# A change to a kernel

A Trainium2 kernel in Tile. Each change is traced through the code before it is run; then its result is given, and at the end why.

## The inputs

From the reference program:

~~~python
kernel_name = 'mk_macaron_d1_jaxref_r4_257eb4'
_drawn_inputs = setup_inputs
def setup_inputs(seed: int=0):
    np.random.seed(seed)
    _w = jnp.asarray
    def _L0_attn_setup():
        import jax, jax.numpy as jnp
        import numpy as np
        MASK_VAL = -1000000000.0
        D_MODEL = 256
        N_HEADS = 16
        key = jax.random.key(seed)
        ks = jax.random.split(key, 7)
        b, n, d = (2, 512, D_MODEL)
        def xavier(k, shape):
            fan_in, fan_out = (shape[1], shape[0])
            lim = float(np.sqrt(6.0 / (fan_in + fan_out)))
            return jax.random.uniform(k, shape, jnp.float32, -lim, lim)
        return {'x': jax.random.normal(ks[0], (b, n, d), jnp.float32), 'Wq': xavier(ks[1], (d, d)), 'bq': jnp.zeros((d,), jnp.float32), 'Wkv': xavier(ks[2], (2 * d, d)), 'bkv': jnp.zeros((2 * d,), jnp.float32), 'Wo': xavier(ks[3], (d, d)), 'bo': jnp.zeros((d,), jnp.float32)}
    _L0_attn_in = _L0_attn_setup()
    def _L0_ffn_setup():
        import jax, jax.numpy as jnp
        import numpy as np
        CAPACITY_FACTOR = 1.25
        key = jax.random.key(seed)
        ks = jax.random.split(key, 6)
        B, S, H, E = (4, 1024, 256, 8)
        scale = 1.0 / np.sqrt(H)
        return {'tokens': jax.random.normal(ks[0], (B, S, H), dtype=jnp.float32), 'gate_w': jax.random.normal(ks[1], (E, H), dtype=jnp.float32) * scale, 'w1': jax.random.normal(ks[2], (E, H, H), dtype=jnp.float32) * scale, 'b1': jax.random.normal(ks[3], (E, H), dtype=jnp.float32) * 0.01, 'w2': jax.random.normal(ks[4], (E, H, H), dtype=jnp.float32) * scale, 'b2': jax.random.normal(ks[5], (E, H), dtype=jnp.float32) * 0.01}
    _L0_ffn_in = _L0_ffn_setup()
    _d = {'L0_attn_x': _L0_attn_in['x'], 'L0_attn_Wq': _L0_attn_in['Wq'], 'L0_attn_bq': _L0_attn_in['bq'], 'L0_attn_Wkv': _L0_attn_in['Wkv'], 'L0_attn_bkv': _L0_attn_in['bkv'], 'L0_attn_Wo': _L0_attn_in['Wo'], 'L0_attn_bo': _L0_attn_in['bo'], 'L0_ffn_gate_w': _L0_ffn_in['gate_w'], 'L0_ffn_w1': _L0_ffn_in['w1'], 'L0_ffn_b1': _L0_ffn_in['b1'], 'L0_ffn_w2': _L0_ffn_in['w2'], 'L0_ffn_b2': _L0_ffn_in['b2']}
    _x0 = _d['L0_attn_x']
    _d['L0_attn_x'] = jax.random.normal(jax.random.fold_in(jax.random.key(seed), 1), (8, 1024, 256), dtype=_x0.dtype)
    del _x0
    return _d
def setup_inputs(seed=0):
    import zlib
    import numpy as np
    out = dict(_drawn_inputs(seed))
    spreads = {'L0_attn_bq': (0.0, 0.8), 'L0_attn_bkv': (0.0, 0.1), 'L0_attn_bo': (0.0, 0.1)}
    factors = {}
    for name, (base, spread) in spreads.items():
        noise = np.random.default_rng([zlib.crc32(name.encode()), seed]).standard_normal(out[name].shape)
        drawn = base * np.exp(spread * noise) if base else spread * noise
        out[name] = jnp.asarray(drawn.astype(out[name].dtype))
    for name, factor in factors.items():
        out[name] = (out[name] * factor).astype(out[name].dtype)
    return out
~~~

## The kernel

This version passes the check below. Parts that the changes do not touch are left out, as marked.

~~~python
from collections import deque
from contextlib import ExitStack
from types import SimpleNamespace
import concourse.bass as bass
import concourse.tile as tile
from concourse import mybir
from concourse.masks import make_causal_mask, make_identity, make_upper_triangular
from concourse._compat import with_exitstack
F32 = mybir.dt.float32
F32R = mybir.dt.float32r
BF16 = mybir.dt.bfloat16
I32 = mybir.dt.int32
AF = mybir.ActivationFunctionType
ALU = mybir.AluOpType
AX = mybir.AxisListType
PSUM = bass.MemoryType.PSUM
DRAM = bass.MemoryType.DRAM
P = 128
EPS = 1e-5
MASK = -1e30
LOWEST = -3e38
# ... lines 22 to 39 left out
):
# ... lines 41 to 54 left out
    on = SimpleNamespace(tensor=nc.tensor, vector=nc.vector, scalar=nc.scalar, gpsimd=nc.gpsimd, sync=nc.sync)
    NOSYNC = mybir.DependencyInfo(mybir.DependencyClass.NoSync, mybir.DependencyReason.DATA)
    const = ctx.enter_context(tc.tile_pool(name="const", bufs=1))
# ... lines 58 to 67 left out
    def ffn_banks(stack, what):
        for tag, bufs in (("wide", 2), ("acc", 2), ("mm", 2)):
            banks[tag] = stack.enter_context(tc.tile_pool(name=f"ps_{tag}_{what}", bufs=bufs, space=PSUM))
# ... lines 71 to 83 left out
    nc.gpsimd.iota(iota_e, pattern=[[1, E]], base=0, channel_multiplier=0, allow_small_or_imprecise_dtypes=True)
    eye = const.tile([P, 2, P], BF16, name="eye")
    above = const.tile([P, 2, P], BF16, name="above")
    for t, op, fill in ((eye, ALU.not_equal, 1.0), (above, ALU.is_ge, MASK)):
        nc.gpsimd.memset(t, 0.0)
        for h in range(2):
            for c in range(2):
                part = t[64 * h : 64 * h + 64, c, :]
                nc.gpsimd.affine_select(
                    out=part, in_=part, pattern=[[-1, P]], compare_op=op, fill=fill, base=64 * c, channel_multiplier=1
                )
    takes = []
    for pr in range(2):
        rows = const.tile([P, 1], F32, name=f"rows{pr}")
        nc.gpsimd.memset(rows, 0.0)
        for k in range(2):
            for h in range(2):
                nc.gpsimd.affine_select(
                    out=rows, in_=rows, pattern=[[0, 1]], compare_op=ALU.not_equal, fill=1.0,
                    base=-(64 * h + 2 * pr + k), channel_multiplier=1,
                )
        take_m = const.tile([P, P], F32R, name=f"take{pr}")
        nc.vector.tensor_copy(take_m, rows.to_broadcast([P, P]))
        takes.append(take_m)
# ... lines 108 to 119 left out
    def weights(pool, bank, transpose, matmul):
# ... lines 121 to 132 left out
        on.vector.tensor_scalar(bqT, bqT, QSCALE, None, ALU.mult)
# ... lines 134 to 208 left out
    def ln_apply(dst, xb, j, mv, r):
        on.vector.tensor_scalar(dst, xb[:, j, :], mv[:, j, 0:1], r, ALU.subtract, ALU.mult)
    def choose(rp, tag, n, lg):
        def new(name, shape=(P, n, E), dt=F32):
            return rp.tile(list(shape), dt, tag=f"{name}{n}", name=f"{name}_{tag}")
        def over_e(a):
            return a.unsqueeze(2).to_broadcast([P, n, E])
        mx = new("mx", (P, n))
        on.vector.tensor_reduce(mx, lg, AX.X, ALU.max)
        lc = new("lc")
        on.vector.tensor_tensor(lc, lg, over_e(mx), ALU.subtract)
        prob = new("prob")
        on.scalar.activation(prob, lc, AF.Exp)
        sm = new("sm", (P, n))
        on.vector.tensor_reduce(sm, prob, AX.X, ALU.add)
        on.vector.reciprocal(sm, sm)
        on.vector.tensor_tensor(prob, prob, over_e(sm), ALU.mult)
        yield
        key = new("key")
        on.vector.tensor_scalar(key, prob, TINY, 1.0, ALU.is_ge, ALU.subtract)
        on.vector.scalar_tensor_tensor(key, key, 1e30, lc, ALU.mult, ALU.min)
        ohs = []
        for k in range(2):
            best = new("best", (P, n))
            on.vector.tensor_reduce(best, key, AX.X, ALU.max)
            cand = new("cand")
            on.vector.tensor_tensor(cand, key, over_e(best), ALU.is_equal)
            on.vector.scalar_tensor_tensor(
                cand, cand, -100.0, iota_e.unsqueeze(1).to_broadcast([P, n, E]), ALU.mult, ALU.add
            )
            first = new("first", (P, n))
            on.vector.tensor_reduce(first, cand, AX.X, ALU.min)
            oh = new(f"oh{k}")
            on.vector.tensor_tensor(oh, cand, over_e(first), ALU.is_equal)
            if k == 0:
                on.vector.scalar_tensor_tensor(key, oh, -1e32, key, ALU.mult, ALU.add)
            ohs.append(oh)
# ... lines 246 to 249 left out
    def run(steps):
        while True:
            try:
                next(steps)
# ... lines 254 to 259 left out
    def any_kept(layer, tally, ps):
# ... lines 261 to 264 left out
        nc.vector.tensor_reduce(counts, ps[:, : TB * E].rearrange("p (t e) -> p e t", e=E), AX.X, ALU.add)
        nc.vector.tensor_scalar(counts, counts, float(CAP), None, ALU.is_le)
        some = route.tile([P, 1], F32, tag=f"some{layer}", name=f"some{layer}")
        nc.vector.tensor_reduce(some, counts, AX.X, ALU.max)
# ... lines 269 to 273 left out
    def routing(layer, logits, wts, slots, idx):
        with tc.tile_pool(name=f"rt{layer}", bufs=1) as rp:
            def new(name, shape=(P, NT, E), dt=F32, bufs=None):
                return rp.tile(list(shape), dt, tag=name, name=f"{name}_{layer}", bufs=bufs)
# ... lines 278 to 282 left out
            def iota(name, n, step=1, channel=0):
                t = new(name, (P, n))
                nc.gpsimd.iota(
                    t, pattern=[[step, n]], base=0, channel_multiplier=channel, allow_small_or_imprecise_dtypes=True
# ... lines 287 to 290 left out
            flat = both.rearrange("p t e -> p (t e)")
            pb = mm(f"pb{layer}")
            nc.tensor.matmul(pb, lhsT=before, rhs=flat, start=True, stop=True)
            pt = mm(f"ptot{layer}")
            nc.tensor.matmul(pt, lhsT=ones, rhs=flat, start=True, stop=True)
# ... lines 296 to 301 left out
            nc.vector.tensor_tensor_scan(
# ... lines 303 to 306 left out
                ALU.mult,
# ... lines 308 to 310 left out
            nc.vector.tensor_tensor(pos, incl, tot, ALU.subtract)
# ... lines 312 to 317 left out
            nc.vector.scalar_tensor_tensor(prob, prob, 0.5, over_t(kept), ALU.mult, ALU.mult)
            for k in range(2):
                pick = new("pick", bufs=2)
                nc.vector.tensor_tensor(pick, ohs[k], slot, ALU.mult)
                pick1 = new("pick1", (P, NT), bufs=2)
                nc.vector.tensor_reduce(pick1, pick, AX.X, ALU.add)
                nc.vector.tensor_copy(slots[k], pick1)
                pick = new("pick", bufs=2)
                nc.vector.tensor_tensor(pick, ohs[k], prob, ALU.mult)
                nc.vector.tensor_reduce(wts[k], pick, AX.X, ALU.add)
# ... lines 328 to 338 left out
            nc.vector.tensor_tensor(
                mt, both.rearrange("p t e -> p e t"), tok.unsqueeze(1).to_broadcast([P, E, NT]), ALU.mult
# ... lines 341 to 344 left out
            for e in range(E):
# ... lines 346 to 352 left out
                nc.gpsimd.tensor_tensor(
                    oh_hi, oh_hi, mt[:, e, :].unsqueeze(2).to_broadcast([P, NT, ST]), ALU.mult
# ... lines 355 to 378 left out
    def experts(layer, w1T, w2T, b1T, xn_d, y_d, idx):
        with tc.tile_pool(name=f"ex{layer}", bufs=2) as ep:
# ... lines 381 to 385 left out
            for e in range(E):
                for s0 in range(0, ST, 4):
                    n = min(4, ST - s0)
                    w = n * P
                    tag = f"{layer}_{e}_{s0}"
                    xgT = ep.tile([P, DC, 512], F32, tag="xgT", name=f"xgT{tag}")
                    for j in range(0, n, 2):
                        pt = mm(f"ptx{tag}_{j}")
                        for i in range(2):
                            s = s0 + j + i
                            xg = ep.tile([P, D], F32, tag="xg", name=f"xg{layer}_{e}_{s}", bufs=8)
# ... lines 397 to 425 left out
                    for j in range(0, n, 2):
                        py = acc(f"py{tag}_{j}")
# ... lines 428 to 446 left out
    def gather_rows(what, t, pool, y_d, slots):
        rows = []
        for k in range(2):
            yg = pool.tile([P, D], F32, tag="yg", name=f"yg{what}_{t}_{k}", bufs=6)
# ... lines 451 to 457 left out
            rows.append(yg)
        return rows
    def add_rows(rows, t, xj, wts):
        for k in range(2):
            nc.vector.scalar_tensor_tensor(xj, rows[k], wts[k][:, t : t + 1], xj, ALU.mult, ALU.add)
    def feed_forward(layer, logits, src, dst):
        stack = ExitStack()
        with stack:
            ffn_banks(stack, f"ffn{layer}")
            wpool = stack.enter_context(tc.tile_pool(name=f"wexp{layer}", bufs=1))
            wts = [wpool.tile([P, NT], F32, name=f"wt{k}_{layer}") for k in range(2)]
            slots = [wpool.tile([P, NT], I32, name=f"slot{k}_{layer}") for k in range(2)]
# ... lines 470 to 480 left out
            for b in range(B):
                xb = x_tile(b, src[b], f"n{layer}")
                st, mv = ln_tiles(f"n{layer}_{b}")
                for j in range(TB):
                    ln_stats(xb, j, st, mv)
                rstd = ln_rstd(mv, f"n{layer}_{b}")[1]
                for j in range(TB):
                    xn = norm.tile([P, D], F32, tag="xn", name=f"xn_n{layer}_{b}_{j}", bufs=4)
# ... lines 489 to 499 left out
    def attention(run_no, src, dst, gate0, logits, tally):
        NU = B * NG
        VW = HD + 1
        FILLS = 3
        stack = ExitStack()
        with stack:
            ps_pair = stack.enter_context(tc.tile_pool(name=f"ps_pair{run_no}", bufs=3, space=PSUM))
            ps_sum = stack.enter_context(tc.tile_pool(name=f"ps_sum{run_no}", bufs=1, space=PSUM))
            ps_bank = stack.enter_context(tc.tile_pool(name=f"ps_bank{run_no}", bufs=1, space=PSUM))
            fixed = stack.enter_context(tc.tile_pool(name=f"fixed{run_no}", bufs=1))
            ap = stack.enter_context(tc.tile_pool(name=f"attn{run_no}", bufs=2))
            ap_route = stack.enter_context(tc.tile_pool(name=f"attn_route{run_no}", bufs=1))
            passing = stack.enter_context(tc.tile_pool(name=f"passing{run_no}", bufs=2, space=DRAM))
            last = {}
            class Lane:
                def __init__(self, engine, what):
                    self.engine, self.what = engine, what
                def __getattr__(self, op):
                    call = getattr(self.engine, op)
                    def pinned(*args, **kwargs):
                        i = call(*args, **kwargs)
                        if self.what in last:
                            tc.add_manual_dep(i.ins, last[self.what], NOSYNC, reason="the source's order")
                        last[self.what] = i.ins.name
                        return i
                    return pinned
            for what in ("tensor", "vector", "scalar", "gpsimd", "sync"):
                setattr(on, what, Lane(getattr(nc, what), what))
            def pair(name):
                return ps_pair.tile([P, 2, 512], F32, tag="pair", name=name)
            spare = [True, 0]
            def bank(name):
                if spare[0]:
                    spare[1] += 1
                    if spare[1] % 2:
                        return ps_sum.tile([P, 512], F32, tag="sum", name=name)
                return ps_bank.tile([P, 512], F32, tag="bank", name=name)
            def matmul(out, lhsT, rhs, start=True, stop=True):
                on.tensor.matmul(out, lhsT=lhsT, rhs=rhs, start=start, stop=stop)
            def transpose(out, in_, n=P):
                on.tensor.transpose(out, in_, ident[:n, :n])
            def product(out, lhsT, rhs, start=True, stop=True):
                for r in range(0, P, 32):
                    matmul(out[r : r + 32], lhsT[:, r : r + 32], rhs, start, stop)
            xbs, xnTs, xns, lns, bases, ons = {}, {}, {}, {}, {}, {}
# ... lines 545 to 550 stand in the diff
                n = TB // 2
                for j in range(0, TB, n):
                    on.sync.dma_start(
                        out=xbs[b][:, j : j + n], in_=src[b, j * P : (j + n) * P].rearrange("(j p) d -> p j d", p=P)
                    )
                    yield 10
            def normed(b, jj):
                mv, ve, rstd = lns[b]
                for j in (2 * jj, 2 * jj + 1):
                    xn = xns[b, j] = norm.tile([P, D], F32, tag="xn", name=f"xn_a{b}_{j}", bufs=4)
                    ln_apply(xn, xbs[b], j, mv, rstd[:, j : j + 1])
                if b:
                    biased(b, jj)
            def biased(b, jj):
                part = xbs[b][:, 2 * jj : 2 * jj + 2, :]
                on.gpsimd.tensor_tensor(part, part, bo_all.unsqueeze(1).to_broadcast([P, 2, D]), ALU.add)
            def biased_late(b):
                for jj in range(TB // 2):
                    biased(b, jj)
                    yield
            def prepare(b):
                st, mv = ln_tiles(f"a{b}", "a")
                for j in range(TB):
                    ln_stats(xbs[b], j, st, mv)
                    yield
                lns[b] = (mv,) + ln_rstd(mv, f"a{b}", "a")
                yield
                normed(b, 0)
                yield
                normed(b, 1)
                yield
            def enter(b):
                xnT = xnTs[b] = ap.tile([P, DC, S], F32, tag="xnT", name=f"xnT{b}", bufs=1)
                for jj in range(TB // 2):
                    pt = bank(f"pta{b}_{jj}")
                    for i in range(2):
                        xn = xns.pop((b, 2 * jj + i))
# ... lines 588 to 599 left out
            def project(b, gp):
                xnT = xnTs[b]
                parts = parts_d[b, gp] = passing.tile([2, 8, 4, HD, S], F32, tag=f"parts{gp}", name=f"parts{b}_{gp}")
                for s0 in range(0, S, 512):
                    for t, (wT, bT, scale) in enumerate(((wqT, bqT, QSCALE), (wkT, bkT, 1.0))):
                        pq = bank(f"pq{b}_{gp}_{s0}_{t}")
                        for o in (0, 256):
                            for c in range(DC):
                                product(
                                    pq[:, o : o + 256],
                                    wT[:, c, gp * P : (gp + 1) * P],
# ... lines 611 to 616 left out
                        whole = ap.tile([P, 512], F32, tag="whole", name=f"whole{b}_{gp}_{s0}_{t}")
                        high = ap.tile([P, 512], F32R, tag="high", name=f"high{b}_{gp}_{s0}_{t}", bufs=3)
                        low = ap.tile([P, 512], F32R, tag="low", name=f"low{b}_{gp}_{s0}_{t}", bufs=3)
                        on.scalar.activation(whole, pq, AF.Identity, bias=bT[:, gp : gp + 1], scale=scale)
                        on.scalar.copy(high, whole)
                        on.gpsimd.tensor_tensor(low.bitcast(F32), whole, high.bitcast(F32), ALU.subtract)
                        for c in range(4):
                            part = (high, low)[c // 2 if t else c % 2]
                            on.sync.dma_start(out=parts[t, :, c, :, s0 : s0 + 512], in_=part.bitcast(F32))
                        yield
            def fetch(u, s0=0, w=S, lag=8):
                b, g = divmod(u, NG)
                gp, k = divmod(g, 2)
                for pr in range(2):
                    for t in range(2):
                        h = 4 * k + 2 * pr
                        on.sync.dma_start(
                            out=qks[u % 3][:, t, pr, s0 : s0 + w].bitcast(F32),
                            in_=parts_d[b, gp][t, h : h + 2].rearrange("h c d s -> (h c d) s")[:, s0 : s0 + w],
                        )
                        yield lag
            def values_of(b):
                xb, xnT = xbs[b], xnTs[b]
                lg = (
                    gate0[0][:, b * TB : (b + 1) * TB, :]
                    if gate0 is not None
                    else ap_route.tile([P, TB, E], F32, tag="lg", name=f"lg{b}")
                )
                for j in range(TB):
                    pv = bank(f"pv{b}_{j}")
                    for c in range(DC):
                        product(
                            pv[:, : D + E],
                            xnT[:, c, j * P : (j + 1) * P],
                            wvT[:, c, :],
                            start=(c == 0),
                            stop=(c == DC - 1),
                        )
                        if c + 1 < DC:
                            yield
                    on.scalar.copy(
                        vaugs[b % 2][:, j, : NH * VW].rearrange("p (h r) -> p h r", r=VW)[:, :, :HD],
                        pv[:, :D].rearrange("p (h r) -> p h r", r=HD),
                    )
                    on.scalar.copy(lg[:, j, :], pv[:, D : D + E])
                    yield
                mv, ve, rstd = lns.pop(b)
                base = bases[b] = ap_route.tile([P, TB, E], F32, tag="base", name=f"base{b}", bufs=3)
                scaled = ap_route.tile([P, TB, E], F32, tag="scaled", name=f"scaled{b}")
                def over_e(a):
                    return a.unsqueeze(2).to_broadcast([P, TB, E])
                def over_t(a):
                    return a.unsqueeze(1).to_broadcast([P, TB, E])
                std = norm.tile([P, TB], F32, tag="std", name=f"std{b}")
                on.gpsimd.tensor_tensor(std, ve, rstd, ALU.mult)
                on.gpsimd.tensor_tensor(base, over_e(mv[:, :, 0]), over_t(gate_sum), ALU.mult)
                on.gpsimd.tensor_tensor(scaled, lg, over_e(std), ALU.mult)
                on.gpsimd.tensor_tensor(base, base, scaled, ALU.add)
                on.gpsimd.tensor_tensor(base, base, over_t(gate_off), ALU.add)
            def gate_first(b):
                if gate0 is not None:
                    lg = gate0[0][:, b * TB : (b + 1) * TB, :]
                    both = (yield from choose(ap_route, f"f{b}", TB, lg))[2]
# ... lines 680 to 729 stand in the diff
                    for h in range(2):
                        on.sync.dma_start(
                            out=negs[u % 2][hf][64 * h : 64 * h + 4].bitcast(F32), in_=rows[4 * h : 4 * h + 4]
# ... lines 733 to 784 stand in the diff
                    for h in range(4):
                        r = 32 * h
                        v0 = (4 * g + h) * VW
# ... lines 788 to 798 stand in the diff
                        on.scalar.copy(att, pav.pop(hf))
                        if u + 1 == NU:
                            last_rows(b, hf, att)
                            return
                        on.sync.dma_start(
# ... lines 804 to 815 stand in the diff
                    ons[b] = ap.tile([P, DC, S], F32, tag="on", name=f"on{b}", bufs=1)
                s = slice(512 * hf, 512 * hf + 512)
# ... lines 818 to 824 stand in the diff
                on.vector.reciprocal(few[:m], few[:m])
                yield lags[1]
# ... lines 827 to 833 stand in the diff
                yield 1
            def last_rows(b, hf, att):
                work.append(turned_rows(b, hf, att))
                work.append(leave(b, range(4 * hf, 4 * hf + 4)))
            def turned_rows(b, hf, att):
                po = bank(f"po{hf}")
                for j in range(4):
                    transpose(po[:, j * P : (j + 1) * P], att[:, j * P : (j + 1) * P])
                rs = ap.tile([P, 4, 4], F32, tag="last_rs", name=f"last_rs{hf}")
                heads = po.rearrange("p (j h r) -> p j h r", h=4, r=32)
                on.vector.reciprocal(rs, heads[:, :, :, HD])
                rows = last_on[0]
                on.vector.tensor_tensor(
                    rows[:, :, P // 2 :].rearrange("p j (h r) -> p j h r", r=HD),
                    heads[:, :, :, :HD],
                    rs.unsqueeze(3).to_broadcast([P, 4, 4, HD]),
                    ALU.mult,
                )
                yield
                pt = bank(f"pot{hf}")
                for j in range(4):
                    transpose(pt[:, j * P : (j + 1) * P], rows[:, j, :])
                on.scalar.copy(ons[b][P // 2 :, DC - 1, 512 * hf : 512 * hf + 512], pt[P // 2 :])
                yield
            gate_lns = {}
            def leave(b, tiles=range(TB)):
                xb = xbs[b]
                if b not in gate_lns:
                    gate_lns[b] = ln_tiles(f"g{b}", "g")
                st, mv = gate_lns[b]
                lg = logits[:, b * TB : (b + 1) * TB, :]
                for j in tiles:
                    px = bank(f"px{b}_{j}")
# ... lines 867 to 883 left out
                    if j + 1 == TB:
# ... lines 885 to 887 left out
                        xbs.pop(b)
                        bases.pop(b)
                        ons.pop(b)
                    yield
            def regate(b):
                st, mv = gate_lns.pop(b)
# ... lines 894 to 897 left out
                on.gpsimd.tensor_tensor(
# ... lines 899 to 901 left out
                    ALU.mult,
                )
                on.gpsimd.tensor_tensor(lg, lg, mean, ALU.subtract)
                on.gpsimd.tensor_tensor(lg, lg, rstd.unsqueeze(2).to_broadcast([P, TB, E]), ALU.mult)
                yield
                yield
                both = (yield from choose(ap_route, f"g{b}", TB, lg))[2]
                on.vector.tensor_tensor(tally, tally, both, ALU.add)
            def drain(work):
                for _ in work:
                    pass
            def take(works):
                while works:
                    try:
                        next(works[0])
                        return
                    except StopIteration:
                        works.popleft()
            drain(read(0))
            turning = weights(ap, bank, transpose, matmul) if gate0 is not None else iter(())
            next(turning, None)
            next(turning, None)
            drain(prepare(0))
            entering = enter(0)
            next(entering)
            next(entering)
            projecting = project(0, 0)
            for _ in range(8):
                next(projecting)
            drain(fetch(0, 0, 512))
            drain(entering)
            drain(projecting)
            drain(fetch(0, 512, 512))
            for pair_of in negs:
                for t in pair_of:
# ... lines 937 to 942 stand in the diff
            side = deque([iter([None] * 12), biased_late(0), prepare(1)])
            timed = []
            behind = [0.0]
            last_on = []
            def gap(rate):
                n = 0
                most = 2 if len(owed) > 2 else 1
                while owed and n < most and owed[0][0] <= count[0]:
                    owed.popleft()[1]()
                    n += 1
                behind[0] += rate
                while behind[0] >= 1:
# ... lines 955 to 961 stand in the diff
                        lag = next(entry[1], None)
# ... lines 963 to 980 stand in the diff
                            work.append(leave(b - 1))
# ... lines 982 to 988 stand in the diff
                elif g == 2:
                    if b + 2 < B:
                        start(read(b + 2), 30)
# ... lines 992 to 998 stand in the diff
                    if b + 1 < B:
                        start(divide(b, 0, 0), 8)
                        start(divide(b, 0, 1), 20)
# ... lines 1002 to 1011 stand in the diff
                    start(fetch(2, lag=5), 26)
                elif u >= 0 and u + 2 < NU:
                    start(fetch(u + 2), 8)
                ms, settle = m_steps(u + 1) if u + 1 < NU else (None, None)
# ... lines 1016 to 1023 stand in the diff
                            continue
                        due()
                        steps[k]()
# ... lines 1027 to 1034 stand in the diff
                    while side:
                        drain(side.popleft())
            while owed:
                owed.popleft()[1]()
            for entry in timed:
                drain(entry[1])
            spare[0] = True
            while work:
                drain(work.popleft())
            drain(regate(B - 1))
            for what in ("tensor", "vector", "scalar", "gpsimd", "sync"):
                setattr(on, what, getattr(nc, what))
    logits = [route.tile([P, NT, E], F32, name=f"logits{k}") for k in range(2)]
    tallies = [tally_tile("0"), tally_tile("1")]
    attention(0, x, out, (logits[0], tallies[0]), logits[1], tallies[1])
    def kept_at_all(layer, tally):
        with ExitStack() as stack:
            ffn_banks(stack, f"count{layer}")
            return any_kept(layer, tally, acc(f"cnt{layer}"))
    somes = [kept_at_all(f"{k}", tallies[k]) for k in range(2)]
    either = route.tile([P, 1], F32, name="either")
    nc.vector.tensor_tensor(either, somes[0], somes[1], ALU.max)
    with tc.If(flag(either, "either") > 0):
        with tc.If(flag(somes[0], "0") > 0):
            feed_forward(0, logits[0], x, xw_d)
            tally = tally_tile("1b")
            attention(1, xw_d, out, None, logits[1], tally)
            nc.vector.tensor_copy(somes[1], kept_at_all("1b", tally))
        with tc.If(flag(somes[1], "1") > 0):
            feed_forward(1, logits[1], out, out)
_INS = [
# ... lines 1066 to 1078 left out
def kernel(**inputs):
# ... lines 1080 to 1086 left out
    for name in _INS:
        a = _np.ascontiguousarray(inputs[name])
        arrays[f"in_{name}_dram"] = a
        args.append(
            nc.dram_tensor(f"in_{name}_dram", a.shape, _mybir.dt.from_np(a.dtype), kind="ExternalInput").ap()
        )
    shape = arrays["in_L0_attn_x_dram"].shape
    args.append(nc.dram_tensor("out_0_dram", shape, F32, kind="ExternalOutput").ap())
# ... lines 1095 to 1098 left out
~~~

## The check

Each version is built for the chip and then run in the instruction-level simulator with its race detector on. The run must end, and the outputs must be finite and agree with the reference within bounds. A version can fail by a data race, a semaphore race, a deadlock, NaN or inf, wrong values, a read of memory that it has not written, or a refusal by the build. The simulator fills memory that was never written with NaN and refuses most reads of bytes that still belong to an earlier tile. Tile gives a tile its slot at its first write; tiles of one tag take their slots in the order in which the code first writes them, while other ready work may be reordered; a deadlock over slots is found when the kernel is built.

## Change 1, to the kernel above

~~~diff
--- before.py
+++ after.py
@@ -545,6 +545,9 @@
             sums_d, parts_d, invs = {}, {}, {}
             qks = [fixed.tile([P, 2, 2, S], F32R, name=f"qk{run_no}_{k}") for k in range(3)]
             negs = [[fixed.tile([P, 512], F32R, name=f"neg{run_no}_{k}_{hf}") for hf in range(2)] for k in range(2)]
+            mx_tiles = [
+                [fixed.tile([P, 2, 2, 4, 4], F32, name=f"mx{run_no}_{k}_{hf}") for hf in range(2)] for k in range(3)
+            ]
             vaugs = [fixed.tile([P, TB, NH * VW + 32 - VW], F32, name=f"vaug{run_no}_{k}") for k in range(2)]
             def read(b):
                 xbs[b] = xpool.tile([P, TB, D], F32, tag="x", name=f"x_a{run_no}_{b}")
@@ -680,50 +683,69 @@
                     on.vector.tensor_tensor(gate0[1], gate0[1], both, ALU.add)
             def m_steps(u):
                 q, k = qks[u % 3][:, 0], qks[u % 3][:, 1]
-                mxs = {}
-                def fill(ib, j0, pr):
-                    hf, i = divmod(ib, 4)
-                    w = min(512, (ib + 1) * P - j0)
-                    last_part = j0 + w == (ib + 1) * P
-                    sm = pair(f"sm{u}_{ib}_{j0}_{pr}")
-                    for h in range(2):
-                        r = 64 * h
-                        matmul(
-                            sm[:, h, :w],
-                            q[r : r + 64, pr, ib * P : (ib + 1) * P],
-                            k[r : r + 64, pr, j0 : j0 + w],
-                            start=True,
-                            stop=not last_part,
-                        )
-                    if last_part:
-                        for c in range(2):
-                            for h in range(2):
-                                r = 64 * h
-                                matmul(
-                                    sm[:, h, w - P : w],
-                                    eye[r : r + 64, c, :],
-                                    above[r : r + 64, c, :],
-                                    start=False,
-                                    stop=(c == 1),
-                                )
-                    if hf not in mxs:
-                        mxs[hf] = ap.tile([P, 2, 2, 2, 4], F32, tag="mx", name=f"mx{u}_{hf}", bufs=3)
-                    on.vector.tensor_reduce(mxs[hf][:, j0 // 512, :, pr, i], sm[:, :, :w], AX.X, ALU.max)
-                todo = [(ib, 0) for ib in (3, 2, 1, 0)]
-                todo += [(ib, 0) for ib in (4, 5, 6, 7)] + [(ib, 512) for ib in (7, 6, 5, 4)]
-                steps = [lambda ib=ib, j0=j0, pr=pr: fill(ib, j0, pr) for ib, j0 in todo for pr in range(2)]
+                def fill(hf, pieces):
+                    sm = pair("sm{}_{}_{}_{}".format(u, *pieces[0][:3]))
+                    for ib, j0, pr, at in pieces:
+                        w = min(512, (ib + 1) * P - j0)
+                        last_part = j0 + w == (ib + 1) * P
+                        for h in range(2):
+                            r = 64 * h
+                            matmul(
+                                sm[:, h, at : at + w],
+                                q[r : r + 64, pr, ib * P : (ib + 1) * P],
+                                k[r : r + 64, pr, j0 : j0 + w],
+                                start=True,
+                                stop=not last_part,
+                            )
+                        if last_part:
+                            for c in range(2):
+                                for h in range(2):
+                                    r = 64 * h
+                                    matmul(
+                                        sm[:, h, at + w - P : at + w],
+                                        eye[r : r + 64, c, :],
+                                        above[r : r + 64, c, :],
+                                        start=False,
+                                        stop=(c == 1),
+                                    )
+                    mx = mx_tiles[u % 3][hf]
+                    ib, j0, pr, at = pieces[0]
+                    own = j0 == 512 * hf
+                    if len(pieces) == 1:
+                        g = (0, 2, 1, 3)[ib % 4]
+                        out, in_ = mx[:, :, pr, g, (0 if own else (0, 1, 3, 1)[ib % 4])], sm
+                    elif pieces[1][2] == pr:
+                        flat = mx[:, :, pr].rearrange("p h g s -> p h (g s)")
+                        out, in_ = flat[:, :, 3:7], sm.rearrange("p h (n w) -> p h n w", w=P)
+                    else:
+                        out, in_ = mx[:, :, :, 2, 0], sm.rearrange("p h (n w) -> p h n w", w=2 * P)
+                    on.vector.tensor_reduce(out, in_, AX.X, ALU.max)
+                todo = []
+                for hf in range(2):
+                    i = 4 * hf
+                    todo += [(hf, [(ib, 0, pr, 0)]) for ib in range(i, i + 4) if hf for pr in range(2)]
+                    j0 = 512 * hf
+                    todo += [(hf, [(i + 3, j0, pr, 0)]) for pr in range(2)]
+                    todo += [(hf, [(i, j0, pr, 0), (i + 2, j0, pr, P)]) for pr in range(2)]
+                    todo += [(hf, [(i + 1, j0, 0, 0), (i + 1, j0, 1, 2 * P)])]
+                steps = [lambda a=a: fill(*a) for a in todo]
                 def settle(hf):
-                    mx = mxs[hf]
-                    if hf:
-                        on.vector.tensor_tensor(mx[:, 0], mx[:, 0], mx[:, 1], ALU.max)
-                    neg = ap.tile([P, 2, 2, 2, 4], F32R, tag="mneg", name=f"mneg{u}_{hf}")
-                    high, low = neg[:, :, :, 0, :], neg[:, :, :, 1, :]
-                    on.vector.tensor_scalar(high, mx[:, 0], -1.0, None, ALU.mult)
+                    mx = ap.tile([P, 4, 2, 2], F32, tag="mxr", name=f"mxr{u}_{hf}")
+                    on.vector.tensor_reduce(
+                        mx.rearrange("p x b a -> p x a b"),
+                        mx_tiles[u % 3][hf].rearrange("p h r (a b) s -> p (h r) a b s", a=2),
+                        AX.X,
+                        ALU.max,
+                    )
+                    mx = mx.rearrange("p x b a -> p x (b a)")
+                    neg = ap.tile([P, 4, 2, 4], F32R, tag="mneg", name=f"mneg{u}_{hf}")
+                    high, low = neg[:, :, 0], neg[:, :, 1]
+                    on.vector.tensor_scalar(high, mx, -1.0, None, ALU.mult)
                     on.vector.scalar_tensor_tensor(
-                        low.bitcast(F32), mx[:, 0], -1.0, high.bitcast(F32), ALU.mult, ALU.subtract
+                        low.bitcast(F32), mx, -1.0, high.bitcast(F32), ALU.mult, ALU.subtract
                     )
                     side = ap.tile([P, 32], F32, tag="mside", name=f"mside{u}_{hf}")
-                    on.vector.transpose(side, neg.bitcast(F32).rearrange("p a b c d -> p (a b c d)"))
+                    on.vector.transpose(side, neg.bitcast(F32).rearrange("p x c i -> p (x c i)"))
                     rows = passing.tile([8, 512], F32, tag="rows", name=f"rows{u}_{hf}")
                     on.sync.dma_start(out=rows.rearrange("c (i s q) -> s c i q", i=4, s=4), in_=side)
                     yield 6
@@ -733,52 +755,69 @@
                         )
                 return steps, settle
             owed = deque()
+            after = {}
             count = [0]
             def e_steps(u):
                 b, g = divmod(u, NG)
                 q, k = qks[u % 3][:, 0], qks[u % 3][:, 1]
                 pav = {}
-                def fill(hf, jb, pr, pTs):
-                    off = max(0, jb - 4 * hf) * P
-                    w = 512 - off
-                    sc = pair(f"sc{u}_{hf}_{jb}_{pr}")
-                    q0 = hf * 512 + off
-                    for h in range(2):
-                        r = 64 * h
-                        matmul(
-                            sc[:, h, :w],
-                            k[r : r + 64, pr, jb * P : (jb + 1) * P],
-                            q[r : r + 64, pr, q0 : q0 + w],
-                            start=True,
-                            stop=False,
-                        )
-                    for h in range(2):
-                        r = 64 * h
-                        matmul(
-                            sc[:, h, :w],
-                            takes[pr][r : r + 64, :],
-                            negs[u % 2][hf][r : r + 64, off:],
-                            start=False,
-                            stop=True,
-                        )
-                    pT = pTs[pr] = ap.tile([P, 2, 512], F32, tag="pT", name=f"pT{u}_{hf}_{jb}_{pr}", bufs=6)
-                    on.scalar.activation(pT[:, :, :w], sc[:, :, :w], AF.Exp)
-                    if jb >= 4 * hf:
+                def fill(hf, pieces, pTs):
+                    sc = pair("sc{}_{}_{}_{}".format(u, hf, *pieces[0][:2]))
+                    i = 4 * hf
+                    for jb, pr, at in pieces:
+                        off = max(0, jb - i) * P
+                        w = 512 - off
+                        q0 = hf * 512 + off
+                        for h in range(2):
+                            r = 64 * h
+                            matmul(
+                                sc[:, h, at : at + w],
+                                k[r : r + 64, pr, jb * P : (jb + 1) * P],
+                                q[r : r + 64, pr, q0 : q0 + w],
+                                start=True,
+                                stop=False,
+                            )
+                        for h in range(2):
+                            r = 64 * h
+                            matmul(
+                                sc[:, h, at : at + w],
+                                takes[pr][r : r + 64, :],
+                                negs[u % 2][hf][r : r + 64, off:],
+                                start=False,
+                                stop=True,
+                            )
+                    pT = ap.tile([P, 2, 512], F32, tag="pT", name="pT{}_{}_{}_{}".format(u, hf, *pieces[0][:2]), bufs=6)
+                    on.scalar.activation(pT, sc, AF.Exp)
+                    jb, pr, _ = pieces[0]
+                    if jb >= i:
+                        if len(pieces) == 1:
+                            part, n = pT[:, :, :P], [[0, 2], [1, P]]
+                        elif pieces[1][1] == pr:
+                            part, n = pT[:, :, : 2 * P].rearrange("p h (n w) -> p h n w", w=P), [[0, 2], [0, 2], [1, P]]
+                        else:
+                            part = pT.rearrange("p h (n w) -> p h n w", w=2 * P)[:, :, :, :P]
+                            n = [[0, 2], [0, 2], [1, P]]
                         on.gpsimd.affine_select(
-                            out=pT[:, :, :P],
-                            in_=pT[:, :, :P],
-                            pattern=[[0, 2], [1, P]],
+                            out=part,
+                            in_=part,
+                            pattern=n,
                             compare_op=ALU.is_ge,
                             fill=0.0,
                             base=0,
                             channel_multiplier=-1,
                         )
-                    if pr == 1:
+                    for jb, pr, at in pieces:
+                        got = pTs.setdefault(jb, {})
+                        got[pr] = (pT, at)
+                        if len(got) < 2:
+                            continue
+                        w = 512 - max(0, jb - i) * P
                         cuts = [(0, w)] if w <= 256 or jb == 0 else [(0, w // 2), (w // 2, w)]
                         for n, cut in enumerate(cuts):
-                            end = n + 1 == len(cuts)
-                            owed.append((count[0] + (5 if jb >= 4 * hf else 3), lambda cut=cut, end=end: values(hf, jb, pTs, cut, end)))
-                def values(hf, jb, pTs, cut, whole):
+                            end = jb == i + 2 and n + 1 == len(cuts)
+                            ready = count[0] + (5 if jb >= i else 3)
+                            owed.append((ready, lambda jb=jb, got=got, cut=cut, end=end: values(hf, jb, got, cut, end)))
+                def values(hf, jb, got, cut, end):
                     if hf not in pav:
                         pav[hf] = ps_sum.tile([P, 512], F32, tag="sum", name=f"pav{u}_{hf}")
                     off = max(0, jb - 4 * hf) * P
@@ -788,11 +827,11 @@
                         matmul(
                             pav[hf][r : r + 32, off + cut[0] : off + cut[1]],
                             vaugs[b % 2][:, jb, v0 : v0 + 32],
-                            pTs[h // 2][:, h % 2, cut[0] : cut[1]],
+                            got[h // 2][0][:, h % 2, got[h // 2][1] + cut[0] : got[h // 2][1] + cut[1]],
                             start=(jb == 0),
-                            stop=(jb == 4 * hf + 3),
-                        )
-                    if jb == 4 * hf + 3 and whole:
+                            stop=(jb == 4 * hf + 2),
+                        )
+                    if end:
                         if g == 0 and hf == 0:
                             sums_d[b] = passing.tile([NH, 32, S], F32, tag="sums", name=f"sums{b}")
                         att = ap.tile([P, 512], F32, tag="att", name=f"att{u}_{hf}")
@@ -804,12 +843,15 @@
                             out=sums_d[b].rearrange("h r s -> (h r) s")[g * P : (g + 1) * P, hf * 512 : hf * 512 + 512],
                             in_=att,
                         )
+                        if (u, hf) in after:
+                            start(after.pop((u, hf)), 1)
                 steps = []
                 for hf in range(2):
-                    for jb in range(4 * hf + 4):
-                        pTs = {}
-                        for pr in range(2):
-                            steps.append(lambda hf=hf, jb=jb, pr=pr, pTs=pTs: fill(hf, jb, pr, pTs))
+                    i, pTs = 4 * hf, {}
+                    todo = [[(jb, pr, 0)] for jb in range(i + 1) for pr in range(2)]
+                    todo += [[(i + 3, pr, 0), (i + 1, pr, P)] for pr in range(2)]
+                    todo += [[(i + 2, 0, 0), (i + 2, 1, 2 * P)]]
+                    steps += [lambda hf=hf, a=a, pTs=pTs: fill(hf, a, pTs) for a in todo]
                 return steps
             def divide(b, gp, hf, n=8, lags=(14, 2, 8, 16)):
                 if b not in ons:
@@ -818,7 +860,7 @@
                 m = n * HD
                 heads = sums_d[b][8 * gp : 8 * gp + n, :, s]
                 row = ons[b][:m, gp, s]
-                few = ap.tile([P, 32], F32, tag="few", name=f"few{b}_{gp}_{hf}")
+                few = ap.tile([P, 32], F32, tag="few", name=f"few{b}_{gp}_{hf}", bufs=3)
                 on.sync.dma_start(out=few[:m], in_=heads[:, HD, :].rearrange("h (k s) -> h k s", s=32))
                 on.sync.dma_start(out=row, in_=heads[:, :HD])
                 yield lags[0]
@@ -827,7 +869,7 @@
                 inv = passing.tile([8, 512], F32, tag="inv", name=f"inv{b}_{gp}_{hf}")
                 on.sync.dma_start(out=inv[:n].rearrange("h (k s) -> h k s", s=32), in_=few[:m])
                 yield lags[2]
-                rs = ap.tile([P, 512], F32, tag="rs", name=f"rs{b}_{gp}_{hf}")
+                rs = ap.tile([P, 512], F32, tag="rs", name=f"rs{b}_{gp}_{hf}", bufs=3)
                 on.sync.dma_start(out=rs[:m], in_=inv[:n].unsqueeze(1).to_broadcast([n, HD, 512]))
                 yield lags[3]
                 on.gpsimd.tensor_tensor(row, row, rs[:m], ALU.mult)
@@ -937,6 +979,9 @@
                     on.gpsimd.memset(t.bitcast(F32), 0.0)
             for t in vaugs:
                 on.gpsimd.memset(t, 1.0)
+            for pair_of in mx_tiles:
+                for t in pair_of:
+                    on.gpsimd.memset(t, -3.0e38)
             drain(fetch(1))
             drain(read(1))
             work = deque([turning, values_of(0)])
@@ -955,7 +1000,7 @@
                     take(work)
                     behind[0] -= 1
             def start(steps, lag=0):
-                timed.append([count[0] + lag, steps])
+                timed.append([count[0] + (3 * lag + 2) // 4, steps])
             def due():
                 for entry in list(timed):
                     while entry[0] <= count[0]:
@@ -963,18 +1008,18 @@
                         if lag is None:
                             timed.remove(entry)
                             break
-                        entry[0] = count[0] + lag
+                        entry[0] = count[0] + (3 * lag + 2) // 4
             settle = None
             for u in range(-1, NU):
                 b, g = divmod(u, NG)
-                rate, every = 17 / 16, FILLS
+                rate, every = 17 / 12, FILLS
                 if u < 0:
-                    rate, every = 23 / 12, 2
+                    rate, every = 23 / 9, 2
                 elif g == 0:
                     spare[0] = False
                     if b == 0:
                         work.append(project(0, 1))
-                        rate = 2
+                        rate = 8 / 3
                     if b + 1 < B:
                         work += [enter(b + 1), project(b + 1, 0)]
                         if b:
@@ -982,7 +1027,7 @@
                         work += [project(b + 1, 1), values_of(b + 1)]
                     if b:
                         start(divide(b - 1, 1, 0), 4)
-                        start(divide(b - 1, 1, 1), 8)
+                        after[u - 1, 1] = divide(b - 1, 1, 1)
                     side.append(gate_first(b))
                 elif g == 1 and b + 1 == B:
                     work.append(leave(b - 1))
@@ -992,7 +1037,7 @@
                     if b + 1 == B:
                         start(divide(b, 0, 0), 12)
                         start(divide(b, 0, 1), 16)
-                        start(divide(b, 1, 0, 4, (8, 1, 6, 8)), 30)
+                        after[u, 0] = divide(b, 1, 0, 4, (8, 1, 6, 8))
                 elif g == 3:
                     if b:
                         side.append(regate(b - 1))
@@ -1002,10 +1047,10 @@
                     if b + 2 < B:
                         side.append(prepare(b + 2))
                     if b + 1 == B:
-                        start(divide(b, 1, 1, 4, (6, 1, 4, 5)), 4)
+                        after[u - 1, 1] = divide(b, 1, 1, 4, (6, 1, 4, 5))
                         last_on.append(ap.tile([P, 4, P], F32, tag="wsb", name="last_on", bufs=4))
                         on.gpsimd.memset(last_on[0], 0.0)
-                        rate = 2
+                        rate = 8 / 3
                 if settle is not None:
                     start(settle(1))
                 if u == 0:
@@ -1016,8 +1061,8 @@
                 es = e_steps(u) if u >= 0 else None
                 if u + 1 == NU:
                     every = 2
-                for k in range(24):
-                    if k == 8 and settle is not None:
+                for k in range(18):
+                    if k == 5 and settle is not None:
                         start(settle(0))
                     for steps in (es, ms):
                         if steps is None:
@@ -1027,8 +1072,7 @@
                         count[0] += 1
                         if count[0] % every == 0:
                             gap(rate)
-                    if k % 2 or u < 0 or g in (0, 3):
-                        take(side)
+                    take(side)
                 if g == NG - 1:
                     while work and u + 1 < NU:
                         drain(work.popleft())
~~~

### Trace

1. The diff in order:
 - `mx_tiles`: six fixed [P,2,2,4,4] tiles, added.
 - `m_steps`: packs pieces into one `pair` tile (two banks), reduces into `mx_tiles`; `settle` uses the new tag `mxr`.
 - `e_steps`: packs pieces into one `sc`/`pT` (tag `pT`, 6 slots), reorders jb to i+3, i+1, i+2, adds the `after` hook.
 - `divide`: `few` and `rs` get 3 slots. `inv` is unchanged.
 - `mx_tiles` memset to -3.0e38.
 - `start`/`due`: lags scaled by `(3 * lag + 2) // 4`.
 - Rates, 24 steps to 18, `k == 5`, three `divide` starts moved to `after`, `take(side)` every k.

2. Does packing break accumulation? For hf=0: ib 3 has w=512; ib 0 (128 at 0) with ib 2 (384 at 128); ib 1 twice (256 at 0 and 256). Each fills 512 columns. A piece runs its start matmul and its eye/above matmuls before the next piece starts. The Trainium skill (PSUM page) says a first matmul clears the bank's bits, not its data, so the finished piece survives. Row half h always writes bank h. In `e_steps` the k and takes matmuls are likewise adjacent per piece. Closed.

3. Do the maxima land right? Same-pr pair: `flat[:, :, 3:7]` is g0 s3, then g1 s0..2, i.e. ib 0 and ib 2. The ib 1 pair goes to g2 s0 for both pr; ib 3 to g3 s0. For hf=1 the j0=0 parts go to g0 s0, g2 s1, g1 s3, g3 s1, with no overlap. The remaining cells hold -3.0e38 from the memset. `settle` splits g into (a b) and stores at b*2+a, so g 0,2,1,3 become rows 0,1,2,3. `neg` keeps the flat order (h pr) c i, 32 columns. Closed.

4. Are `negs` written before their reads? hf=0 has 5 steps, so hf=1 reads from k=5. `settle(1)` starts at the unit's first count c0 and its lag 6 becomes 5, so the writes are emitted at c0+5. In the last unit, with one count per k, `due()` at k=5 sees c0+5 and runs before `steps[5]`. It closes with no count to spare.

5. Does `fetch(2, lag=5)` run after `project(0, 1)`? Lag 26 becomes 20. By then 6 gaps at 8/3 give about 16 takes; the first fetch (t=0) needs the first 12 of about 16 yields. The t=1 fetch comes at 24, after 8 gaps. Closed.

6. Can `pT` run out? Per unit, es at step k sees relative count 2k, and gaps come at 3, 6, ..., 36 (c0 = 18+36u is divisible by 3). Owed for hf=0: jb0 ready 7; jb3 and both cuts of jb1 ready 11; jb2 ready 13. Carried in: jb7, jb5 twice, jb6. Gap 3 pops jb7, jb5a; gap 6 jb5b, jb6; gap 9 jb0; gap 12 jb3, jb1a; gap 15 jb1b, jb2. So the tile of k=2 is released after es 7, ahead of k=8. In hf=1, k=9 is released at gap 27 (after es 13), k=11 at gap 30, and k=15 at the next gap 6. Each precedes the step six later. In the last unit, k=2 is released after es 9, when `sc` of k=11 would be the first to block, so this also closes.

7. `values` and masks: jb0 covers all 512 columns with start, so later cuts accumulate. `end` falls on jb i+2, last in owed order. The `affine_select` parts are the first 128 columns of each diagonal piece. Correct.

8. Now `divide` under the new timing. Its slots: `few` 3, `rs` 3, but `inv = passing.tile([8, 512], F32, tag="inv", ...)` comes from `passing` with `bufs=2`. An `inv` slot is freed only by the DMA `on.sync.dma_start(out=rs[:m], in_=inv[:n]...)`, emitted after the third lag. The writing DMA is also `on.sync`. Does any unit hold three `inv` tiles at once?

9. Usual batches: at g=3, `divide(b,0,0)` lag 8 becomes 6 and `(0,1)` lag 20 becomes 15. Lags 14,2,8,16 become 11,2,6,12. `inv` is written at 19 and read at 25; the second is written at 28. At the next g=0, (1,0) writes at 16 and reads at 22; (1,1), started at gap 6, writes at 20 and reads at 26. At most two are open. Closed.

10. Last batch, b=7, g=2, counts relative to the unit:
 - (0,0): lag 12 becomes 9; reciprocal 20; `inv` write 22; `rs` read 28.
 - (0,1): lag 16 becomes 12; reciprocal 23; write 25; read 31.
 - (1,0): `after[u, 0]` fires when this unit's hf=0 jb2 is popped at gap 15 (step 6); start at 16; lags 8,1,6,8 become 6,1,5,6; reciprocal 22; write 23; read 28.
 The sync order is therefore `inv` write (0,0), write (1,0), write (0,1), and only then the reads at 28, 28 and 31. Three tiles want two slots.

11. Was that so before? (1,0) started at 30: writes at 28, 32 and 39, first read at 36. The first slot was freed in emission order before the third write, so the removed lag of 30 carried the spacing.

12. Could the scheduler move a read ahead of the third write? `Lane.pinned` calls `tc.add_manual_dep(i.ins, last[self.what], NOSYNC, ...)` for every sync instruction, so the `rs` read of (0,0) must come after the `inv` write of (0,1). That write needs the slot held by `inv` of (0,0) or (1,0), whose readers both come later on sync. The cycle is: third write, slot release, `rs` read, third write.

13. Does it hinge on gap 15? If jb2 were popped at 18, (1,0) would start at 19 and write at 26, still before the first read at 28. The overlap holds there too.

14. Remaining places: `leave(6)` is appended at g=1, and the final multiply of `divide(6,1,1)` falls at count 38, ahead of the first gap at 39. Space grows by about 3.5 KB per partition and the total cannot be formed. The certain fault is the `inv` slot cycle, independent of data and fixed by emission order; the forecast is a deadlock over slots found when the kernel is built.

Verdict before the run: it deadlocks (chance of passing: 5 in 100).

### Result

The version passed the check. It also gave the right result on a Trainium2 chip.

## Why change 1 passed

A near version deadlocked:

~~~text
DeadlockException: Deadlock detected!
Tile few7_1_0_18025 (needed by I-18026, InstDMACopy from kernel.py::520) is waiting for a slot of tag 'few' of pool 'attn0' (bufs=2); all of that tag's slots are held by few7_0_0_17942, few7_0_1_17987.
Tile sc30_1_4_1_18137 (needed by I-18138, InstMatmult from kernel.py::520) is waiting for a slot of tag 'pair' of pool 'ps_pair0' (bufs=3); all of that tag's slots are held by sm31_7_0_0_18088, sm31_7_0_1_18105, sm31_7_512_0_18125.
If the tiles on a line above must be live at the same time, raise bufs= for their tag or give some of them another tag.
  line 1139, in kernel: with _tile.TileContext(nc) as tc:
~~~

From that version to this one:

~~~diff
--- before.py
+++ after.py
@@ -861,5 +861,5 @@
                 heads = sums_d[b][8 * gp : 8 * gp + n, :, s]
                 row = ons[b][:m, gp, s]
-                few = ap.tile([P, 32], F32, tag="few", name=f"few{b}_{gp}_{hf}")
+                few = ap.tile([P, 32], F32, tag="few", name=f"few{b}_{gp}_{hf}", bufs=3)
                 on.sync.dma_start(out=few[:m], in_=heads[:, HD, :].rearrange("h (k s) -> h k s", s=32))
                 on.sync.dma_start(out=row, in_=heads[:, :HD])
@@ -870,5 +870,5 @@
                 on.sync.dma_start(out=inv[:n].rearrange("h (k s) -> h k s", s=32), in_=few[:m])
                 yield lags[2]
-                rs = ap.tile([P, 512], F32, tag="rs", name=f"rs{b}_{gp}_{hf}")
+                rs = ap.tile([P, 512], F32, tag="rs", name=f"rs{b}_{gp}_{hf}", bufs=3)
                 on.sync.dma_start(out=rs[:m], in_=inv[:n].unsqueeze(1).to_broadcast([n, HD, 512]))
                 yield lags[3]
~~~

The risky place is unit 30 (b=7, g=2), where three `divide` generators overlap. `after[u, 0] = divide(b, 1, 0, 4, (8, 1, 6, 8))` starts the third one as soon as the half's values finish. With the scaled lags, relative to the unit's start, the `few` tiles are first written at 9, 12 and 16. The first is released by the `inv` write at 22, on the same pinned sync queue. Three are therefore live, and `bufs=3` on `few` holds exactly them.

The near version had two slots. Its message names `few7_1_0` waiting while `few7_0_0` and `few7_0_1` hold them. The releasing DMA comes later on sync. The reciprocal of `few7_1_0` at 22 likely stops vector, so the `sm31` reductions from 23 do not run, and `sc30_1_4_1` finds no `pair` slot.

`rs` is written at 28, 28 and 31 and first read at 34, so three live there too. Whether two slots would have failed is not run.

`inv` has three tiles written at 22, 23 and 25 before any read at 28, from a DRAM pool with `bufs=2`. The build passed regardless, so that pool likely does not hold a write back by the slot rule the message shows for `attn0`. No printed page states this. The deciding rule for `few` comes from the message and the `Lane` code.

The trace in hindsight. Step 12 went wrong: "That write needs the slot held by `inv` of (0,0) or (1,0)". It assumed that `passing`, opened with `space=DRAM`, blocks on slots as an SBUF pool does. The result contradicts that. The counts themselves, `inv` writes at 22, 23 and 25 and reads at 28, 28 and 31, recompute, and the ids in the message are consistent with the third generator starting near 16. The printed code does not state how a DRAM pool treats a third tile, so the cycle deserved less than certainty.

Step 8 named `few` and `rs` with 3 slots, but step 10 never applied its own times to them. Doing so gives `few` at 9, 12 and 16 against a release at 22, which is what `bufs=3` covers, and shows why the line was added. The fault that the trace did forecast, the `inv` cycle, is not met in the passing version's build. Steps 2 to 7 closed without contradiction by the result.

To carry over. When retimed generators on one pinned queue overlap more than before, count live tiles for each SBUF tag against `bufs` at the densest unit. Do not carry the SBUF slot rule over to a DRAM pool as certain unless code, page or message shows it.
